# A change to a kernel

A Trainium2 kernel in Tile. Each change is traced through the code before it is run; then its result is given, and at the end why.

## The inputs

The reference program's inputs, by name, type and shape:

~~~text
x: float32 [1, 256, 1024]
ctx_4096: float32 [1, 4096, 1024]
L0_xattn_Wq: float32 [1536, 1024]
L0_xattn_Wk: float32 [384, 1024]
L0_xattn_Wv: float32 [384, 1024]
L0_xattn_Wo: float32 [1024, 1536]
L0_attn_w_q: float32 [1024, 1024]
L0_attn_w_k: float32 [1024, 1024]
L0_attn_w_v: float32 [1024, 1024]
L0_attn_w_out: float32 [1024, 1024]
L0_ffn_route_w: float32 [8, 1024]
L0_ffn_A: float32 [8, 16, 1024]
L0_ffn_Bw: float32 [8, 1024, 16]
L1_xattn_Wq: float32 [1024, 1024]
L1_xattn_Wk: float32 [1024, 256]
L1_xattn_Wv: float32 [1024, 256]
L1_xattn_Wo: float32 [1024, 1024]
L1_attn_Wq: float32 [1024, 1024]
L1_attn_Wk: float32 [1024, 256]
L1_attn_Wv: float32 [1024, 256]
L1_attn_Wo: float32 [1024, 1024]
L1_attn_cos: float32 [1024, 32]
L1_attn_sin: float32 [1024, 32]
L1_ffn_rmsnorm_weight: float32 [1024]
L1_ffn_Wg: float32 [2752, 1024]
L1_ffn_Wu: float32 [2752, 1024]
L1_ffn_Wd: float32 [1024, 2752]
~~~

## The kernel

This version passes the check below. Parts that the changes do not touch are left out, as marked.

~~~python
from contextlib import ExitStack
import concourse.bass as bass
import concourse.tile as tile
from concourse import mybir
from concourse.masks import make_identity
from concourse._compat import with_exitstack
F32 = mybir.dt.float32
F32R = mybir.dt.float32r
BF = mybir.dt.bfloat16
I32 = mybir.dt.int32
U32 = mybir.dt.uint32
AF = mybir.ActivationFunctionType
ALU = mybir.AluOpType
AX = mybir.AxisListType
PSUM = bass.MemoryType.PSUM
DRAM = bass.MemoryType.DRAM
D = 1024
NC8 = 8
Q = 256
# ... lines 20 to 22 left out
def f32(ap):
    return ap.bitcast(F32)
def plain(ap):
    return ap.bitcast(F32) if ap.dtype == F32R else ap
class K:
# ... lines 28 to 30 left out
    def load(self, dst, src):
        self.nc.sync.dma_start(out=plain(dst), in_=plain(src))
    def split(self, hi, lo, src, hi_eng="act", lo_eng="dve"):
# ... lines 34 to 40 left out
    def mm3(self, out, lh, ll, rh, rl, start, stop):
        mm = self.nc.tensor.matmul
        mm(out, lhsT=lh, rhs=rh, start=start, stop=False)
        mm(out, lhsT=lh, rhs=rl, start=False, stop=False)
        mm(out, lhsT=ll, rhs=rh, start=False, stop=stop)
def setup(k):
    nc, tc, ctx = k.nc, k.tc, k.ctx
    const = ctx.enter_context(tc.tile_pool(name="const", bufs=1))
    k.const = const
    k.ident = const.tile([128, 128], F32, name="ident")
# ... lines 51 to 54 left out
    k.st = {}
    k.dram = ctx.enter_context(tc.tile_pool(name="scratch", bufs=1, space=DRAM))
# ... lines 57 to 69 left out
def x_final(k, t, n):
    if n == 0:
        k.st[t] = k.const.tile([128, 2, 6], F32, tag=f"ln_st{t}", name=f"ln_st{t}", bufs=2)
# ... lines 73 to 83 left out
def transpose_split(k, ps, t, src, hi, lo, tag="ps"):
# ... lines 85 to 93 left out
def ln_transposed(k, sp, ps, xn, hi, lo, tag="ps"):
    for t in range(2):
        layernorm(k, sp, t, xn[:, t, :])
        transpose_split(k, ps, t, xn[:, t, :], hi, lo, tag)
# ... lines 98 to 100 left out
def l0_xattn(k):
# ... lines 102 to 111 left out
    with ExitStack() as ph:
        qp = ph.enter_context(tc.tile_pool(name="q0", bufs=1))
        qh = qp.tile([97, 16, Q], F32R, name="q0h")
        ql = qp.tile([96, 16, Q], F32R, name="q0l")
        with ExitStack() as pa:
            wst = pa.enter_context(tc.tile_pool(name="a_wst", bufs=3))
            cp = pa.enter_context(tc.tile_pool(name="a_ctx", bufs=2))
            wkp = pa.enter_context(tc.tile_pool(name="a_wk", bufs=1))
            wp = pa.enter_context(tc.tile_pool(name="a_w", bufs=1))
            op = pa.enter_context(tc.tile_pool(name="a_out", bufs=2))
            sm = pa.enter_context(tc.tile_pool(name="a_small", bufs=1))
# ... lines 123 to 129 left out
                p = ps.tile([128, 512], F32, tag="ps", name="q_ps")
# ... lines 131 to 166 left out
                    p = ps.tile([128, 512], F32, tag="ps", name="k_ps")
# ... lines 168 to 177 left out
            def max_row(j):
                mx = sm.tile([128, 8], F32, tag="mx", name="mx0", bufs=2)
# ... lines 180 to 183 left out
                        p = ps.tile([128, 512], F32, tag="ps", name="mt_ps")
# ... lines 185 to 189 left out
                p = ps.tile([128, 512], F32, tag="ps", name="mt_ps")
# ... lines 191 to 221 left out
                    p = ps.tile([128, 512], F32, tag="ps", name="v_ps")
# ... lines 223 to 231 left out
            kvw = kv_weights()
# ... lines 233 to 247 left out
            xn = cp.tile([128, 2, D], F32, tag="craw", name="xn")
# ... lines 249 to 264 left out
        with ExitStack() as pb:
            op = pb.enter_context(tc.tile_pool(name="b_o", bufs=1))
            wop = pb.enter_context(tc.tile_pool(name="b_wo", bufs=1))
            pp = pb.enter_context(tc.tile_pool(name="b_p", bufs=4))
# ... lines 269 to 273 left out
            sc = float(1.0 / 96.0 ** 0.5)
            parts = [(0, 9), (9, 9), (18, 8), (26, 8)]
            part_of = {t0 + i: n for n, (t0, c) in enumerate(parts) for i in range(c)}
            def kv_load(j, n):
# ... lines 278 to 283 left out
                for dst, src in ((kh[:, :c * 128], k0h[j, :, t0 * 128:(t0 + c) * 128]), (kl[:, :c * 128], k0l[j, :, t0 * 128:(t0 + c) * 128]),
                                 (vh[:, :c, :], v0h[j, :, t0:t0 + c, :]), (vl[:, :c, :], v0l[j, :, t0:t0 + c, :])):
                    q.dma_start(out=plain(dst), in_=plain(src))
                return kh, kl, vh, vl
            def scores(j, st, kv):
                kh, kl, vh, vl = kv
                c0 = (st - parts[part_of[st]][0]) * 128
# ... lines 291 to 297 left out
                eh = pp.tile([128, 2, 512], F32R, tag="eh", name="eh")
                e = pp.tile([128, 2, 512], F32, tag="e", name="e", bufs=2)
                el = pp.tile([128, 2, 512], F32R, tag="el", name="el")
                nc.scalar.activation(eh, p, AF.Exp, scale=sc)
                nc.scalar.activation(e, p, AF.Exp, scale=sc)
                nc.vector.tensor_tensor(el, e, f32(eh), ALU.subtract)
                return eh, el
            def av(o, st, kv, e):
                kh, kl, vh, vl = kv
                eh, el = e
                i = st - parts[part_of[st]][0]
                for u in range(2):
                    nc.tensor.matmul(o[:97, u, :], lhsT=vh[:, i, :], rhs=eh[:, u, :], start=st == 0, stop=False)
                    nc.tensor.matmul(o[:96, u, :], lhsT=vl[:, i, :], rhs=eh[:, u, :], start=False, stop=False)
                    nc.tensor.matmul(o[:97, u, :], lhsT=vh[:, i, :], rhs=el[:, u, :], start=False, stop=st == NT - 1)
            def wo_load(j, n):
                raw = wop.tile([128, 3, 512], F32, tag="wor", name="wor", bufs=1)
                k.load(raw, ap["wo0"][j][:, :, n * 512:(n + 1) * 512])
                wh = wop.tile([128, 3, 512], F32R, tag="woh", name="woh", bufs=2)
                wl = wop.tile([128, 3, 512], F32R, tag="wol", name="wol", bufs=2)
                k.split(wh, wl, raw, lo_eng="pool")
                return wh, wl
            def finish(j, o, ws):
                os_ = op.tile([97, 4, Q], F32, tag="os", name="os")
                nc.scalar.copy(os_.rearrange("p h q -> p (h q)"), o[:97].rearrange("p u q -> p (u q)"))
                yield
                d = psx.tile([128, 512], F32, tag="x", name="den")
                for c in range(8):
                    nc.tensor.transpose(d[:, c:c + 1], os_[96:97, c // 2, (c % 2) * 128:(c % 2 + 1) * 128], k.ident[96:97, 96:97])
# ... lines 327 to 329 left out
                at = op.tile([128, 3, Q], F32, tag="at", name="at")
                for u in range(2):
                    b = psx.tile([128, 512], F32, tag="x", name="bc")
                    for c in range(4):
                        nc.tensor.matmul(b[:96, c * 128:(c + 1) * 128], lhsT=rc[:, 4 * u + c:4 * u + c + 1].to_broadcast([128, 96]),
                                         rhs=k.ident, start=True, stop=True)
                    for v in range(2):
                        h = 2 * u + v
                        for r0 in (0, 32, 64):
                            c, r1 = divmod(96 * h + r0, 128)
                            nc.vector.tensor_tensor(at[r1:r1 + 32, c, :], os_[r0:r0 + 32, h, :], b[r0:r0 + 32, v * Q:(v + 1) * Q], ALU.mult)
                        yield
                ah = op.tile([128, 3, Q], F32R, tag="ah", name="ah")
                al = op.tile([128, 3, Q], F32R, tag="al", name="al")
                k.split(ah, al, at)
                yield
                for n in range(2):
                    wh, wl = ws[n]
                    for t in range(2):
                        p = psx.tile([128, 512], F32, tag="x", name="xo")
                        for c in range(3):
                            k.mm3(p, ah[:, c, t * 128:(t + 1) * 128], al[:, c, t * 128:(t + 1) * 128],
                                  wh[:, c, :], wl[:, c, :], c == 0, c == 2)
                        xs = k.x[:, t, n * 512:(n + 1) * 512]
                        nc.vector.tensor_tensor(xs, xs, p, ALU.add)
# ... lines 355 to 360 left out
            steps = [(j, st) for j in range(4) for st in range(NT)]
# ... lines 362 to 365 left out
            for n in range(len(steps) + 2):
                if n < len(steps):
                    j, st = steps[n]
                    if (j, st) == (3, 0):
# ... lines 370 to 373 left out
                    kn = (j, part_of[st])
                    if kn not in kvs:
                        kvs[kn] = kv_load(*kn)
                    pend.append((j, st, kvs[kn], scores(j, st, kvs[kn])))
                if n >= 2:
# ... lines 379 to 383 left out
                    if pst in (18, 22):
                        wo.append(wo_load(pj, len(wo)))
# ... lines 386 to 393 left out
class SecondPass:
    def __init__(self, k, es):
        self.k, self.es = k, es
    def begin(self):
# ... lines 398 to 404 left out
        k.load(raw[:, :, :128], k.ap["wkb"][0])
        k.split(self.wkh, self.wkl, raw[:, :, :128], lo_eng="pool")
        raw = self.raw()
        k.load(raw, k.ap["wv1"][0])
        k.split(self.wvh, self.wvl, raw, lo_eng="pool")
# ... lines 410 to 416 left out
    def pieces(self, fp, fps):
        k, nc = self.k, self.k.nc
        for b in range(NB):
            s0 = b * BLK
            raw = self.raw()
            k.load(raw, k.ap["ctx"][b])
            ch, cl = [], []
            for u in range(4):
                h = fp.tile([128, 2, BLK], F32R, tag="f_ch", name="f_ch", bufs=6)
                l = fp.tile([128, 2, BLK], F32R, tag="f_cl", name="f_cl", bufs=6)
                k.split(h, l, raw[:, 2 * u:2 * u + 2, :], lo_eng="pool")
                ch.append(h)
                cl.append(l)
# ... lines 430 to 436 left out
            nc.scalar.copy(kf, p[:, :BLK])
            nc.scalar.copy(kh, kf)
            nc.gpsimd.tensor_tensor(kl, kf, f32(kh), ALU.subtract)
            k.load(k.k1h[128:256, s0:s0 + BLK], kh)
            k.load(k.k1l[128:256, s0:s0 + BLK], kl)
            v = fp.tile([128, 2, 8, 32], F32, tag="f_v", name="f_v", bufs=2)
            for t in range(2):
                p = fps.tile([128, 512], F32, tag="fps", name="f_vps")
                for c in range(8):
                    yield
                    k.mm3(p[:, :256], ch[c // 2][:, c % 2, t * 128:(t + 1) * 128], cl[c // 2][:, c % 2, t * 128:(t + 1) * 128],
                          self.wvh[:, c, :], self.wvl[:, c, :], c == 0, c == 7)
                nc.scalar.copy(v[:, t], p[:, :256].rearrange("p (g d) -> p g d", g=8))
            for t in range(2):
                k.load(k.v1[:, :, 2 * b + t, :].rearrange("g p d -> p g d"), v[:, t])
def proj(k, ps, xh, xl, t, wh, wl, n):
    p = ps.tile([128, 512], F32, tag="ps", name="proj")
    for c in range(8):
        k.mm3(p[:, :n], xh[:, c, t * 128:(t + 1) * 128], xl[:, c, t * 128:(t + 1) * 128], wh[:, c, :], wl[:, c, :], c == 0, c == 7)
    return p[:, :n]
def weights(k, wp, src, n=256, lo_eng="both"):
    raw = wp.tile([128, 8, n], F32, tag="w_raw", name="w_raw", bufs=2)
    k.load(raw, src)
    wh = wp.tile([128, 8, n], F32R, tag="w_hi", name="w_hi", bufs=2)
    wl = wp.tile([128, 8, n], F32R, tag="w_lo", name="w_lo", bufs=2)
    for u in range(2):
# ... lines 463 to 473 stand in the diff
        if c % 2:
            x_final(k, t, c // 2)
def masks(k):
    nc = k.nc
    k.identb = k.const.tile([128, 128], BF, name="identb")
    nc.vector.tensor_copy(k.identb, k.ident)
    z = k.const.tile([128, 128], F32, name="mask_f")
    nc.gpsimd.memset(z, 0.0)
# ... lines 482 to 516 stand in the diff
    for n in range(3):
        p = ps.tile([128, 4, 128], F32, tag="ps", name="pt")
        for i in range(4):
            nc.tensor.transpose(p[:, i], pr[:, i, n * 128:(n + 1) * 128], k.ident)
        if n == 1:
# ... lines 522 to 528 stand in the diff
        mm(o[r0:r0 + d, c0 + 128:c0 + 256], lhsT=v[:, 0, :], rhs=pt[:, 1, i], start=True, stop=False)
        mm(o[r0:r0 + d, c0 + 128:c0 + 256], lhsT=v[:, 1, :], rhs=pt[:, 2, i], start=False, stop=True)
class Later:
    def __init__(self, lag):
        self.lag, self.held = lag, []
    def add(self, f):
        self.held.append(f)
        if len(self.held) > self.lag:
            self.run()
    def run(self):
        f = self.held.pop(0)
        if f is not None:
            f()
    def flush(self):
        while self.held:
            self.run()
def rope(k, sp, p, d, cs, pairs):
    nc = k.nc
    n = 256 // d
    pv = p.rearrange("p (h d) -> p h d", d=d)
    a = sp.tile([128, n, d], F32, tag="r_a", name="r_a", bufs=2)
    b = sp.tile([128, n, d], F32, tag="r_b", name="r_b", bufs=2)
    r = sp.tile([128, 256], F32, tag="r_o", name="r_o", bufs=2 if d == 64 else 4)
    nc.vector.tensor_tensor(a, pv, cs[:, 0, :].unsqueeze(1).to_broadcast([128, n, d]), ALU.mult)
    for to, fr in pairs:
        nc.vector.tensor_tensor(b[:, :, to], pv[:, :, fr], cs[:, 1, to].unsqueeze(1).to_broadcast([128, n, d // 2]), ALU.mult)
    nc.gpsimd.tensor_tensor(r, a.rearrange("p h d -> p (h d)"), b.rearrange("p h d -> p (h d)"), ALU.add)
    return r
def l0_attn(k, wp, sp, ps):
    nc, ap = k.nc, k.ap
    xn = sp.tile([128, 2, D], F32, tag="xn", name="xn1")
    xh = sp.tile([128, 8, Q], F32R, tag="xh", name="xh1")
    xl = sp.tile([128, 8, Q], F32R, tag="xl", name="xl1")
    ln_transposed(k, sp, ps, xn, xh, xl)
    cs = sp.tile([128, 2, 2, 64], F32, name="cs0")
    k.load(cs, ap["rope0"])
    qT = sp.tile([128, 8, Q], F32, tag="qT", name="qT")
    kT = sp.tile([128, 8, Q], F32, tag="kT", name="kT")
    v = sp.tile([128, 2, D], F32, tag="xn", name="v0")
    ah = sp.tile([128, 8, Q], F32R, tag="xh", name="ah1")
    al = sp.tile([128, 8, Q], F32R, tag="xl", name="al1")
    pairs = ((slice(0, 64, 2), slice(1, 64, 2)), (slice(1, 64, 2), slice(0, 64, 2)))
    later = Later(1)
    def rows(dst, g, t, r):
        def turn():
            p = ps.tile([128, 2, 128], F32, tag="ps", name="qt")
            for u in range(2):
                nc.tensor.transpose(p[:, u], r[:, u * 128:(u + 1) * 128], k.ident)
            nc.scalar.copy(dst[:, 2 * g:2 * g + 2, t * 128:(t + 1) * 128], p)
        return turn
    for g in range(4):
        for nm, dst in (("wq2", qT), ("wk2", kT)):
            wh, wl = weights(k, wp, ap[nm][g])
            for t in range(2):
                later.add(rows(dst, g, t, rope(k, sp, proj(k, ps, xh, xl, t, wh, wl, 256), 64, cs[:, t], pairs)))
        wh, wl = weights(k, wp, ap["wv2"][g])
        for t in range(2):
# ... lines 586 to 606 stand in the diff
    values(*last)
    out_proj(k, ps, wp, ap["wo2"], ah, al)
def l0_ffn(k, wp, sp, ps):
    nc, ap = k.nc, k.ap
    mm = nc.tensor.matmul
    ra = sp.tile([128, 8, 136], F32, tag="c_pt", name="ra", bufs=2)
    k.load(ra, ap["ra"])
    bw = sp.tile([128, D], F32, tag="kT", name="bw")
    k.load(bw, ap["bw"])
    it = sp.tile([128, 8], F32, name="it")
    nc.gpsimd.iota(it, pattern=[[1, 8]], base=0, channel_multiplier=0, allow_small_or_imprecise_dtypes=True)
    xn = sp.tile([128, 2, D], F32, tag="xn", name="xn2")
    xt = sp.tile([128, 8, Q], F32, tag="qT", name="xt2")
    ln_transposed(k, sp, ps, xn, xt, None)
    whT = sp.tile([128, 2, 128], F32, name="whT")
    for t in range(2):
        p = ps.tile([128, 512], F32, tag="ps", name="ra_ps")
        for c in range(8):
            mm(p[:, :136], lhsT=xt[:, c, t * 128:(t + 1) * 128], rhs=ra[:, c, :], start=c == 0, stop=c == 7)
        lg = sp.tile([128, 136], F32, tag="lg", name="lg", bufs=2)
        nc.scalar.copy(lg, p[:, :136])
# ... lines 628 to 634 left out
        nc.vector.tensor_scalar(rw, it, fi, m8[:, 0:1], ALU.is_equal, ALU.mult)
        wh = sp.tile([128, 8, 16], F32, tag="wh", name="wh", bufs=2)
        nc.vector.tensor_tensor(wh, lg[:, 8:136].rearrange("p (e r) -> p e r", r=16),
                                rw.unsqueeze(2).to_broadcast([128, 8, 16]), ALU.mult)
        p = ps.tile([128, 512], F32, tag="ps", name="wh_ps")
        nc.tensor.transpose(p[:, :128], wh.rearrange("p e r -> p (e r)"), k.ident)
        nc.scalar.copy(whT[:, t, :], p[:, :128])
        for n in range(2):
            p = ps.tile([128, 512], F32, tag="ps", name="bw_ps")
            mm(p, lhsT=whT[:, t, :], rhs=bw[:, n * 512:(n + 1) * 512], start=True, stop=True)
            xs = k.x[:, t, n * 512:(n + 1) * 512]
            nc.vector.tensor_tensor(xs, xs, p, ALU.add)
            x_final(k, t, n)
class L1Cross:
    NS = CTX // 128
    def __init__(self, k, es):
        self.k = k
        tc = k.tc
        self.qp = es.enter_context(tc.tile_pool(name="d_q", bufs=1))
        self.psm = es.enter_context(tc.tile_pool(name="d_psm", bufs=2, space=PSUM))
        self.psx = es.enter_context(tc.tile_pool(name="d_psx", bufs=1, space=PSUM))
        self.qs = self.qp.tile([97, 8, 4, Q], F32R, name="qs")
        self.kst = []
        self.ks = {}
        for i in range(2):
            self.new_kst(self.qp)
    def new_kst(self, pool):
        t = pool.tile([97, CTX], F32R, name=f"kst{len(self.kst)}")
        self.k.nc.gpsimd.memset(f32(t[96:97, :]), 1.0)
        self.kst.append(t)
    def keys(self, g):
        k = self.k
        kk = self.kst[g % 3]
        for r0, src in ((0, k.k1h), (32, k.k1l), (64, k.k1h)):
            k.load(kk[r0:r0 + 32, :], src[32 * g:32 * g + 32, :])
        self.ks[g] = kk
    def queries(self):
        k, nc, qs = self.k, self.k.nc, self.qs
        with ExitStack() as e2:
            sp = e2.enter_context(k.tc.tile_pool(name="d_x", bufs=1))
            ps = e2.enter_context(k.tc.tile_pool(name="d_xps", bufs=2, space=PSUM))
            xn = sp.tile([128, 2, D], F32, name="xn3")
            xh = sp.tile([128, 8, Q], F32R, name="xh3")
            xl = sp.tile([128, 8, Q], F32R, name="xl3")
            ln_transposed(k, sp, ps, xn, xh, xl)
            for g in range(8):
                wh, wl = weights(k, sp, k.ap["wq3"][g], 128)
                p = ps.tile([128, 512], F32, tag="ps", name="q_ps")
                for c in range(8):
                    k.mm3(p[:, :Q], wh[:, c, :], wl[:, c, :], xh[:, c, :], xl[:, c, :], c == 0, c == 7)
                for j in range(4):
                    pj = p[32 * j:32 * j + 32, :Q]
                    nc.scalar.copy(qs[0:32, g, j, :], pj)
                    nc.vector.tensor_tensor(qs[64:96, g, j, :], pj, f32(qs[0:32, g, j, :]), ALU.subtract)
                nc.vector.tensor_copy(qs[32:64, g, :, :], f32(qs[0:32, g, :, :]))
    def maxima(self, g):
        k, nc, qs = self.k, self.k.nc, self.qs
        part = self.qp.tile([128, 8, 8], F32, tag="part", name="part", bufs=2)
        for jt in range(8):
            j, t = divmod(jt, 2)
            for sb in range(8):
                p = self.psm.tile([128, 512], F32, tag="ps", name="mx_ps")
                nc.tensor.matmul(p, lhsT=qs[0:96, g, j, t * 128:(t + 1) * 128], rhs=self.ks[g][0:96, sb * 512:(sb + 1) * 512],
                                 start=True, stop=True)
                nc.vector.tensor_reduce(part[:, jt, sb:sb + 1], p, AX.X, ALU.max)
                if jt < 7 or sb < 7:
                    yield
        mx = self.qp.tile([128, 8], F32, tag="mx", name="mx1", bufs=2)
        nc.vector.tensor_reduce(mx, part, AX.X, ALU.max)
        p = self.psx.tile([128, 512], F32, tag="x", name="mt")
        nc.tensor.transpose(p[:8, :128], mx, k.ident)
        mrow = self.qp.tile([8, 128], F32R, tag="mrow", name="mrow1", bufs=2)
        nc.vector.tensor_scalar(mrow, p[:8, :128], -1.0, None, ALU.mult)
        ms = k.dram.tile([8, 128], F32R, name=f"m_l1_{g}")
        k.load(ms, mrow)
        k.load(qs[96:97, g].rearrange("o j q -> o (j q)"), ms.rearrange("(o c) q -> o (c q)", o=1))
        yield
    def attention(self):
        k, nc, qs = self.k, self.k.nc, self.qs
        mm = nc.tensor.matmul
        sc = float(32.0 ** -0.5)
        NS = self.NS
        with ExitStack() as es:
            tc = k.tc
            pp = es.enter_context(tc.tile_pool(name="d_p", bufs=1, side="right"))
            wp = es.enter_context(tc.tile_pool(name="d_w", bufs=2, side="right"))
            pss = es.enter_context(tc.tile_pool(name="d_pss", bufs=2, space=PSUM, side="right"))
            pso = es.enter_context(tc.tile_pool(name="d_pso", bufs=1, space=PSUM, side="right"))
            self.new_kst(pp)
            vst = [pp.tile([128, NS, 33], F32, name=f"vst{i}") for i in range(2)]
            for v in vst:
                nc.gpsimd.memset(v[:, :, 32:33], 1.0)
            def values(g):
                vv = vst[g % 2]
                k.load(vv[:, :, 0:32], k.v1[g])
                return vv
            def wo_load(g):
                raw = wp.tile([128, D], F32, tag="wor", name="wor")
                k.load(raw, k.ap["wo3"][g])
                wh = wp.tile([128, D], F32R, tag="woh", name="woh")
                wl = wp.tile([128, D], F32R, tag="wol", name="wol")
                k.split(wh, wl, raw, lo_eng="pool")
                return wh, wl
            def finish(g, o, wh, wl):
                os_ = pp.tile([128, 512], F32, tag="os", name="os1")
                for u in range(2):
                    nc.scalar.copy(os_[64 * u:64 * u + 33], o[64 * u:64 * u + 33])
                yield
                rc = pp.tile([128, 8], F32, tag="rc", name="rc3")
                for u, pool, tag in ((0, self.psx, "x"), (1, self.psm, "ps")):
                    d = pool.tile([128, 512], F32, tag=tag, name="den3")
                    r = 64 * u + 32
                    for c in range(4):
                        nc.tensor.transpose(d[:, c:c + 1], os_[r:r + 1, c * 128:(c + 1) * 128], k.ident[r:r + 1, r:r + 1])
# ... lines 749 to 751 left out
                for t in range(2):
                    for j in range(4):
                        mm(b[32 * j:32 * j + 32, t * 128:(t + 1) * 128], lhsT=rc[:, 2 * j + t:2 * j + t + 1].to_broadcast([128, 32]),
                           rhs=k.ident, start=True, stop=True)
                at = pp.tile([128, Q], F32, tag="at", name="at")
                for j in range(4):
                    u, v = divmod(j, 2)
                    nc.vector.tensor_tensor(at[32 * j:32 * j + 32, :], os_[64 * u:64 * u + 32, v * Q:(v + 1) * Q],
                                            b[32 * j:32 * j + 32, :Q], ALU.mult)
                yield
                ah = pp.tile([128, Q], F32R, tag="ah", name="ah3")
                al = pp.tile([128, Q], F32R, tag="al", name="al3")
                k.split(ah, al, at)
                yield
                for t in range(2):
                    for n in range(2):
# ... lines 768 to 771 left out
                        k.mm3(p, ah[:, t * 128:(t + 1) * 128], al[:, t * 128:(t + 1) * 128],
                              wh[:, n * 512:(n + 1) * 512], wl[:, n * 512:(n + 1) * 512], True, True)
                        xs = k.x[:, t, n * 512:(n + 1) * 512]
                        nc.vector.tensor_tensor(xs, xs, p, ALU.add)
# ... lines 776 to 778 left out
            vv = values(0)
            fin = iter(())
            for g in range(8):
                kk = self.ks[g]
# ... lines 783 to 786 left out
                def av(st, e):
                    for u in range(2):
                        mm(o[64 * u:64 * u + 33, :], lhsT=vv[:, st, :], rhs=e[:, u, :], start=st == 0, stop=st == NS - 1)
                pend = []
                done = 0
                for st in range(0, NS + 2, 2):
                    new = []
                    for s_ in (st, st + 1) if st < NS else ():
                        p = pss.tile([128, 2, 512], F32, tag="s", name="s3")
                        for u in range(2):
                            mm(p[:, u, :], lhsT=kk[:, s_ * 128:(s_ + 1) * 128], rhs=qs[:, g, 2 * u:2 * u + 2, :], start=True, stop=True)
                        e = pp.tile([128, 2, 512], F32, tag="e", name="e3", bufs=4)
                        nc.scalar.activation(e, p, AF.Exp, scale=sc)
                        new.append((s_, e))
                        while done < min(64, 64 * (s_ - 1) / 26):
                            next(mu, None)
                            done += 1
                    for x in pend:
                        av(*x)
                    pend = new
                    if st:
                        next(fin, None)
                    if st == 20:
                        wo = wo_load(g)
                for _ in mu:
                    pass
                if g < 7:
                    vv = values(g + 1)
                fin = finish(g, o, *wo)
                next(fin)
            for _ in fin:
# ... lines 818 to 882 stand in the diff
    nc = k.nc
    s = pool.tile([128, n], F32, tag=tag + "_s", name=tag + "_s", bufs=2)
    r = pool.tile([128, n], F32, tag=tag + "_r", name=tag + "_r", bufs=2)
    nc.vector.tensor_scalar(s, am, 1.0 / 127.0, 1e-8, ALU.mult, ALU.max)
    nc.vector.reciprocal(r, s)
    return s, r
class QuantWeights:
    def __init__(self, k):
        self.k = k
        k.wgT = k.dram.tile([11, 128, 8, 256], BF, name="wgT")
        k.wuT = k.dram.tile([11, 128, 8, 256], BF, name="wuT")
        k.wdT = k.dram.tile([8, 128, 22, 128], BF, name="wdT")
        k.wsg = k.dram.tile([22 * 128], F32, name="wsg")
        k.wsu = k.dram.tile([22 * 128], F32, name="wsu")
        k.wsd = k.dram.tile([D], F32, name="wsd")
        k.magic = k.const.tile([128, 1], F32, name="magic")
        k.nc.vector.memset(k.magic, MAGIC)
        self.todo = []
        for src, dst, ws in (("wg", k.wgT, k.wsg), ("wu", k.wuT, k.wsu)):
            for i in range(11):
                self.todo.append(lambda src=src, dst=dst, ws=ws, i=i: self.up_pair(k.ap[src], dst, ws, i))
        for i in range(8):
            self.todo.append(lambda i=i: self.down_rows(k.ap["wd"], k.wdT, k.wsd, i))
# ... lines 906 to 908 left out
    def step(self):
        while True:
            if self.gen is None:
# ... lines 912 to 919 left out
    def between(self):
        while self.gen is not None:
# ... lines 922 to 925 left out
    def raw(self, src, n, w):
        t = self.pool.tile([128, D], F32, tag=self.tag, name="qw_raw")
        self.k.load(t[:n, :w], src)
# ... lines 929 to 931 left out
    def absmax(self, am, t, n, w):
        self.k.nc.vector.tensor_reduce(am[:n], t[:n, :w], AX.X, ALU.max, apply_absolute_value=True)
    def scales(self, am, n, dst):
        nc = self.k.nc
        s, r = self.tmp([128, 1], "s"), self.tmp([128, 1], "r")
        nc.vector.tensor_scalar(s[:n], am[:n], 1.0 / 127.0, 1e-8, ALU.mult, ALU.max)
        nc.vector.reciprocal(r[:n], s[:n])
        self.k.load(dst.rearrange("(p o) -> p o", o=1), s[:n])
        return r
    def ints(self, t, r, n, w, dst):
        nc = self.k.nc
        nb = (w + 127) // 128
        nc.scalar.activation(t[:n, :w], t[:n, :w], AF.Identity, bias=self.k.magic[:n], scale=r[:n])
        q = self.tmp([128, D], "q", BF, 3)
        if n < 128 or w < nb * 128:
            nc.gpsimd.memset(q, 0.0)
        nc.vector.tensor_scalar(q[:n, :w], t[:n, :w], MAGIC, None, ALU.subtract)
        nc.sync.dma_start_transpose(out=dst, in_=q[:, :nb * 128])
    def up_pair(self, src, dst, ws, i):
        qt = self.tmp([128, 8, 256], "t", BF)
        for u in range(2):
            r0 = i * 256 + u * 128
            n = min(128, II - r0)
            t = self.raw(src[r0:r0 + n, :], n, D)
            am = self.tmp([128, 1], "am")
            self.absmax(am, t, n, D)
            r = self.scales(am, n, ws[r0:r0 + n])
            yield
            self.ints(t, r, n, D, qt[:, :, u * 128:(u + 1) * 128])
            if u == 1:
                self.k.nc.sync.dma_start(out=dst[i], in_=qt)
            yield
    def down_rows(self, src, dst, ws, i):
        ams = self.tmp([128, 3], "am3")
        ts = []
        cols = [(c, min(D, II - c)) for c in range(0, II, D)]
        for n, (c, w) in enumerate(cols):
            ts.append(self.raw(src[i * 128:(i + 1) * 128, c:c + w], 128, w))
            self.absmax(ams[:, n:n + 1], ts[n], 128, w)
            yield
        am = self.tmp([128, 1], "am")
        self.k.nc.vector.tensor_reduce(am, ams, AX.X, ALU.max)
        r = self.scales(am, 128, ws[i * 128:(i + 1) * 128])
        for t, (c, w) in zip(ts, cols):
            qt = self.tmp([128, 8, 128], "t", BF)
            nb = (w + 127) // 128
            self.ints(t, r, 128, w, qt[:, :nb, :])
            self.k.nc.sync.dma_start(out=dst[i, :, c // 128:c // 128 + nb, :], in_=qt[:, :nb, :])
            yield
def quantize(k, pool, y, q, r):
    nc = k.nc
    nc.scalar.activation(y, y, AF.Identity, bias=k.magic, scale=r)
    nc.vector.tensor_scalar(q, y, MAGIC, None, ALU.subtract)
def ffn_consts(k, pool):
    def bc(src, n, name):
        t = pool.tile([128, n], F32, name=name)
        k.load(t, src[0:n].partition_broadcast(128))
        return t
# ... lines 990 to 996 stand in the diff
        mv = moments(k, sp, t)
# ... lines 998 to 1004 stand in the diff
        nc.vector.tensor_tensor(am, am, f, ALU.mult)
        st, r = scale_of(k, wgp, am, 1, "a5")
        nc.vector.tensor_tensor(r, r, f, ALU.mult)
# ... lines 1008 to 1014 stand in the diff
    return qT, s
# ... lines 1016 to 1024 stand in the diff
    ws = {}
# ... lines 1026 to 1033 stand in the diff
        c0 = c * 512
        n = min(512, II - c0)
        pg = ps.tile([128, 512], F32, tag="ps", name="pg")
        pu = ps.tile([128, 512], F32, tag="ps", name="pu")
        for i in range(2 * c, min(2 * c + 2, 11)):
            if i not in ws:
                up_weights(i)
            o = (i - 2 * c) * 256
            m = min(256, n - o)
            for w, p in zip(ws[i], (pg, pu)):
# ... lines 1044 to 1050 stand in the diff
        nc.vector.scalar_tensor_tensor(up[:, :n], pu[:, :n], s[t], wsu[:, c0:c0 + n], ALU.mult, ALU.mult)
        nc.scalar.activation(sg[:, :n], gt[:, :n], AF.Silu)
        hh = h[:, t, c0:c0 + n]
        nc.vector.tensor_tensor(hh, up[:, :n], sg[:, :n], ALU.mult)
        nc.vector.tensor_reduce(pm[:, t, c:c + 1], hh, AX.X, ALU.max, apply_absolute_value=True)
# ... lines 1056 to 1065 stand in the diff
    for t in range(2):
        am2 = sp.tile([128, 1], F32, tag="am6", name="am6", bufs=2)
        nc.vector.tensor_reduce(am2, pm[:, t], AX.X, ALU.max)
        s2, r2 = scale_of(k, sp, am2, 1, "b5")
        for c in range(6):
            c0 = c * 512
            n = min(512, II - c0)
            quantize(k, sp, h[:, t, c0:c0 + n], hq[:, t, c0:c0 + n], r2)
            p = ps.tile([128, 4, 128], F32, tag="ps", name="ht5")
            nb = (n + 127) // 128
            for i in range(nb):
                m = min(128, n - i * 128)
                mm(p[:m, i], lhsT=hq[:, t, c0 + i * 128:c0 + i * 128 + m], rhs=k.identb, start=True, stop=True)
            for a, b, m in ((0, n // 128, 128), (n // 128, nb, n % 128)):
                if b > a:
                    nc.scalar.copy(hT[:m, 4 * c + a:4 * c + b, t * 128:(t + 1) * 128], p[:m, a:b])
        for n in range(2):
            p = ps.tile([128, 512], F32, tag="ps", name="dn")
            for i in range(22):
                m = min(128, II - i * 128)
                mm(p, lhsT=hT[:m, i, t * 128:(t + 1) * 128], rhs=wd[:m, 4 * n:4 * n + 4, i, :], start=i == 0, stop=i == 21)
            os_ = o[:, t, n * 512:(n + 1) * 512]
            nc.vector.scalar_tensor_tensor(os_, p, s2, wsd[:, n * 512:(n + 1) * 512], ALU.mult, ALU.mult)
            nc.vector.tensor_tensor(os_, os_, k.x[:, t, n * 512:(n + 1) * 512], ALU.add)
            k.load(out[t * 128:(t + 1) * 128, n * 512:(n + 1) * 512], os_)
@with_exitstack
def kernel_body(ctx, tc, ap, out, upto=9):
# ... lines 1093 to 1099 left out
    with ExitStack() as tail:
        with ExitStack() as ec:
            with ef:
                second = k.second.blocks()
                with ExitStack() as es:
                    wp = es.enter_context(tc.tile_pool(name="c_w", bufs=1))
                    sp = es.enter_context(tc.tile_pool(name="c_sb", bufs=1))
                    ps = es.enter_context(tc.tile_pool(name="c_ps", bufs=2, space=PSUM))
                    if upto > 0:
                        l0_attn(k, wp, sp, ps)
                    if upto > 1:
                        l0_ffn(k, wp, sp, ps)
# ... lines 1112 to 1120 left out
            if upto > 3:
                ew = ExitStack()
                wp = ew.enter_context(tc.tile_pool(name="e_w", bufs=1, side="right"))
                kvw = [weights(k, wp, ap[n][0], lo_eng="pool") for n in ("wk4", "wv4")]
            if upto > 2:
                cross.attention()
        if upto > 3:
            wgp = tail.enter_context(tc.tile_pool(name="e_wg", bufs=1))
            ps = tail.enter_context(tc.tile_pool(name="e_ps", bufs=4, space=PSUM))
            with tc.tile_pool(name="e_sb", bufs=1) as sp:
                l1_attn(k, wp, sp, ps, kvw)
                if upto > 4:
                    rw, *consts = ffn_consts(k, wgp)
                    qT, s = ffn_input(k, sp, wgp, ps, rw)
            ew.close()
            if upto > 4:
                wgp2 = tail.enter_context(tc.tile_pool(name="e_wg2", bufs=1, side="right"))
                with tc.tile_pool(name="e_f", bufs=1) as sp:
                    l1_ffn(k, wgp, wgp2, sp, ps, consts, qT, s, out)
# ... lines 1140 to 1142 left out
def pack(inputs):
# ... lines 1144 to 1156 left out
    f["wo0"] = np.ascontiguousarray(a["L0_xattn_Wo"].T.reshape(4, 3, 128, D).transpose(0, 2, 1, 3))
# ... lines 1158 to 1166 left out
    ra = np.concatenate([a["L0_ffn_route_w"], a["L0_ffn_A"].reshape(128, D)], axis=0)
    f["ra"] = chunks(ra.T, 136)[0]
    f["bw"] = np.ascontiguousarray(a["L0_ffn_Bw"].transpose(0, 2, 1).reshape(128, D))
    f["wq3"] = chunks(a["L1_xattn_Wq"], 128)
    f["wo3"] = np.ascontiguousarray(a["L1_xattn_Wo"].reshape(8, 128, D))
    for n, m in (("wq4", "Wq"), ("wk4", "Wk"), ("wv4", "Wv"), ("wo4", "Wo")):
        f[n] = chunks(a["L1_attn_" + m], 256)
    f["cos1"] = np.ascontiguousarray(a["L1_attn_cos"][:Q])
    f["sin1"] = np.ascontiguousarray(a["L1_attn_sin"][:Q])
# ... lines 1176 to 1179 left out
def kernel(**inputs):
# ... lines 1181 to 1188 left out
    out = nc.dram_tensor("out_0_dram", (Q, D), F32, kind="ExternalOutput").ap()
# ... lines 1190 to 1192 left out
    return r.results[0]["out_0_dram"].reshape(1, Q, D)
~~~

## The check

Each version is built for the chip and then run in the instruction-level simulator with its race detector on. The run must end, and the outputs must be finite and agree with the reference within bounds. A version can fail by a data race, a semaphore race, a deadlock, NaN or inf, wrong values, a read of memory that it has not written, or a refusal by the build. The simulator fills memory that was never written with NaN and refuses most reads of bytes that still belong to an earlier tile. Tile gives a tile its slot at its first write; tiles of one tag take their slots in the order in which the code first writes them, while other ready work may be reordered; a deadlock over slots is found when the kernel is built.

## Change 1, to the kernel above

~~~diff
--- before.py
+++ after.py
@@ -463,11 +463,11 @@
         v = slice(4 * u, 4 * u + 4)
         k.split(wh[:, v], wl[:, v], raw[:, v], lo_eng=("pool", "dve")[u] if lo_eng == "both" else lo_eng)
     return wh, wl
-def out_proj(k, ps, wp, src, ah, al):
+def out_proj(k, ps, wp, src, ah, al, lo_eng="pool"):
     ws = {}
     for c, t in ((0, 0), (0, 1), (1, 0), (1, 1), (2, 0), (3, 0), (2, 1), (3, 1)):
         if c not in ws:
-            ws[c] = weights(k, wp, src[c], lo_eng="pool")
+            ws[c] = weights(k, wp, src[c], lo_eng=lo_eng)
         p = proj(k, ps, ah, al, t, *ws[c], 256)
         xs = k.x[:, t, c * 256:(c + 1) * 256]
         k.nc.vector.tensor_tensor(xs, xs, p, ALU.add)
@@ -482,35 +482,32 @@
     nc.gpsimd.affine_select(z, z, pattern=[[-1, 128]], compare_op=ALU.is_ge, fill=-1e30, base=0, channel_multiplier=1)
     k.maskb = k.const.tile([128, 128], BF, name="maskb")
     nc.vector.tensor_copy(k.maskb, z)
-def causal_softmax(k, sp, ps, heads, sc):
+def causal_softmax(k, sp, ps, score, sc):
     nc = k.nc
-    mm = nc.tensor.matmul
     mx = sp.tile([128, 2, 4], F32, tag="c_mx", name="c_mx", bufs=2)
     nb = sp.tile([128, 2, 4], F32, tag="c_nb", name="c_nb", bufs=2)
     sm = sp.tile([128, 2, 4], F32, tag="c_sm", name="c_sm", bufs=2)
     pr = sp.tile([128, 4, 384], F32, tag="c_p", name="c_p", bufs=2)
     ss = []
-    for i, (q, kk, v) in enumerate(heads):
-        s = ps.tile([128, 384], F32, tag="s", name="sc", bufs=4)
+    for u in range(2):
+        s = ps.tile([128, 2, 2, 256], F32, tag="s", name="sc", bufs=2)
         ss.append(s)
-        for n, (t, kt) in enumerate(((0, 0), (1, 0), (1, 1))):
-            dst = s[:, n * 128:(n + 1) * 128]
-            mm(dst, lhsT=q[:, t * 128:(t + 1) * 128], rhs=kk[:, kt * 128:(kt + 1) * 128], start=True, stop=t != kt)
-            if t == kt:
-                mm(dst, lhsT=k.identb, rhs=k.maskb, start=False, stop=True)
-        nc.vector.tensor_reduce(mx[:, 0, i:i + 1], s[:, 0:128], AX.X, ALU.max)
-        nc.vector.tensor_reduce(mx[:, 1, i:i + 1], s[:, 128:384], AX.X, ALU.max)
-    nc.vector.tensor_scalar(nb, mx, -sc, None, ALU.mult)
-    for i, s in enumerate(ss):
-        nc.scalar.activation(pr[:, i, 0:128], s[:, 0:128], AF.Exp, bias=nb[:, 0, i:i + 1], scale=sc, accum_out=sm[:, 0, i:i + 1])
-        nc.scalar.activation(pr[:, i, 128:384], s[:, 128:384], AF.Exp, bias=nb[:, 1, i:i + 1], scale=sc, accum_out=sm[:, 1, i:i + 1])
+        for i in range(2):
+            score(2 * u + i, s[:, i])
+        for t in range(2):
+            nc.vector.tensor_reduce(mx[:, t, 2 * u:2 * u + 2], s[:, :, t, :128 * (t + 1)], AX.X, ALU.max)
+        nc.vector.tensor_scalar(nb[:, :, 2 * u:2 * u + 2], mx[:, :, 2 * u:2 * u + 2], -sc, None, ALU.mult)
+    for i in range(4):
+        for t in range(2):
+            nc.scalar.activation(pr[:, i, 128 * t:128 + 256 * t], ss[i // 2][:, i % 2, t, :128 * (t + 1)], AF.Exp,
+                                 bias=nb[:, t, i:i + 1], scale=sc, accum_out=sm[:, t, i:i + 1])
     rc = sp.tile([128, 2, 4], F32, tag="c_rc", name="c_rc", bufs=2)
     nc.vector.reciprocal(rc, sm)
     for i in range(4):
         nc.vector.tensor_scalar(pr[:, i, 0:128], pr[:, i, 0:128], rc[:, 0, i:i + 1], None, ALU.mult)
         nc.vector.tensor_scalar(pr[:, i, 128:384], pr[:, i, 128:384], rc[:, 1, i:i + 1], None, ALU.mult)
     return pr
-def causal_values(k, sp, ps, heads, pr, avd):
+def causal_values(k, sp, ps, vs, pr, avd):
     nc = k.nc
     mm = nc.tensor.matmul
     pt = sp.tile([128, 3, 4, 128], F32, tag="c_pt", name="c_pt", bufs=2)
@@ -522,7 +519,7 @@
             nc.vector.tensor_copy(pt[:, n], p)
         else:
             nc.scalar.copy(pt[:, n], p)
-    for i, (q, kk, v) in enumerate(heads):
+    for i, v in enumerate(vs):
         o, r0, c0 = avd(i)
         d = v.shape[2]
         mm(o[r0:r0 + d, c0:c0 + 128], lhsT=v[:, 0, :], rhs=pt[:, 0, i], start=True, stop=True)
@@ -586,21 +583,24 @@
             nc.scalar.copy(v[:, t, g * 256:(g + 1) * 256], proj(k, ps, xh, xl, t, wh, wl, 256))
             later.add(None)
     later.flush()
-    def heads(g):
-        hs = []
-        for i in range(4):
-            h = 4 * g + i
-            r0 = 64 * (h % 2)
-            hs.append((qT[r0:r0 + 64, h // 2, :], kT[r0:r0 + 64, h // 2, :], v[:, :, h * 64:(h + 1) * 64]))
-        return hs
+    def score(g, i, s):
+        h = 4 * g + i
+        r0 = 64 * (h % 2)
+        q, kk = qT[r0:r0 + 64, h // 2, :], kT[r0:r0 + 64, h // 2, :]
+        for t, kt in ((0, 0), (1, 0), (1, 1)):
+            dst = s[:, t, kt * 128:(kt + 1) * 128]
+            nc.tensor.matmul(dst, lhsT=q[:, t * 128:(t + 1) * 128], rhs=kk[:, kt * 128:(kt + 1) * 128], start=True, stop=t != kt)
+            if t == kt:
+                nc.tensor.matmul(dst, lhsT=k.identb, rhs=k.maskb, start=False, stop=True)
     def values(g, pr):
         ot = ps.tile([128, 2, 256], F32, tag="ps", name="ot")
-        causal_values(k, sp, ps, heads(g), pr, lambda i: (ot.rearrange("p u q -> p (u q)"), 64 * (i % 2), 256 * (i // 2)))
+        vs = [v[:, :, h * 64:(h + 1) * 64] for h in range(4 * g, 4 * g + 4)]
+        causal_values(k, sp, ps, vs, pr, lambda i: (ot.rearrange("p u q -> p (u q)"), 64 * (i % 2), 256 * (i // 2)))
         nc.scalar.copy(ah[:, 2 * g:2 * g + 2, :], ot)
         nc.vector.tensor_tensor(al[:, 2 * g:2 * g + 2, :], ot, f32(ah[:, 2 * g:2 * g + 2, :]), ALU.subtract)
     last = None
     for g in range(4):
-        pr = causal_softmax(k, sp, ps, heads(g), 0.125)
+        pr = causal_softmax(k, sp, ps, lambda i, s: score(g, i, s), 0.125)
         if last is not None:
             values(*last)
         last = (g, pr)
@@ -818,65 +818,62 @@
                 pass
 def l1_attn(k, wp, sp, ps, kvw):
     nc, ap = k.nc, k.ap
-    xn = sp.tile([128, 2, D], F32, tag="xn", name="xn4")
     xh = sp.tile([128, 8, Q], F32R, tag="xh", name="xh4")
     xl = sp.tile([128, 8, Q], F32R, tag="xl", name="xl4")
-    ln_transposed(k, sp, ps, xn, xh, xl)
-    cs = sp.tile([128, 2, 2, 32], F32, name="cs1")
-    k.load(cs[:, :, 0, :], ap["cos1"].rearrange("(t p) d -> p t d", p=128))
-    k.load(cs[:, :, 1, :], ap["sin1"].rearrange("(t p) d -> p t d", p=128))
-    nc.vector.tensor_scalar(cs[:, :, 1, 0:16], cs[:, :, 1, 0:16], -1.0, None, ALU.mult)
-    pairs = ((slice(0, 16), slice(16, 32)), (slice(16, 32), slice(0, 16)))
-    qT = sp.tile([128, 8, Q], F32, tag="qT", name="qT4")
-    kT = sp.tile([128, 8, Q], F32, tag="kT", name="kT4")
+    qs = sp.tile([96, 32, Q], F32R, tag="qs", name="qs4")
+    ks = sp.tile([96, 8, Q], F32R, tag="ks", name="ks4")
     v = sp.tile([128, 2, 256], F32, name="v4")
-    later = Later(2)
-    def key_rows(t, r):
-        rr = sp.tile([128, 8, 4, 32], F32, tag="rr", name="rr", bufs=2)
-        nc.vector.tensor_copy(rr, r.rearrange("p (g d) -> p g d", g=8).unsqueeze(2).to_broadcast([128, 8, 4, 32]))
-        def turn():
-            for u in range(2):
-                p = ps.tile([128, 4, 128], F32, tag="ps", name="kt4")
-                for i in range(4):
-                    nc.tensor.transpose(p[:, i], rr[:, 4 * u + i].rearrange("p j d -> p (j d)"), k.ident)
-                nc.scalar.copy(kT[:, 4 * u:4 * u + 4, t * 128:(t + 1) * 128], p)
-        return turn
-    def query_rows(g, t, r):
-        def turn():
-            p = ps.tile([128, 2, 128], F32, tag="ps", name="qt4")
-            for u in range(2):
-                nc.tensor.transpose(p[:, u], r[:, u * 128:(u + 1) * 128], k.ident)
-            nc.scalar.copy(qT[:, 2 * g:2 * g + 2, t * 128:(t + 1) * 128], p)
-        return turn
-    wh, wl = kvw[0]
-    for t in range(2):
-        later.add(key_rows(t, rope(k, sp, proj(k, ps, xh, xl, t, wh, wl, 256), 32, cs[:, t], pairs)))
-    wh, wl = kvw[1]
-    for t in range(2):
-        nc.scalar.copy(v[:, t, :], proj(k, ps, xh, xl, t, wh, wl, 256))
-        later.add(None)
-    for g in range(4):
-        wh, wl = weights(k, wp, ap["wq4"][g])
+    with k.tc.tile_pool(name="e_proj", bufs=1) as pp:
+        xn = pp.tile([128, 2, D], F32, tag="xn", name="xn4")
+        ln_transposed(k, pp, ps, xn, xh, xl)
+        cs = pp.tile([128, 2, 2, 32], F32, name="cs1")
+        k.load(cs[:, :, 0, :], ap["cos1"].rearrange("(t p) d -> p t d", p=128))
+        k.load(cs[:, :, 1, :], ap["sin1"].rearrange("(t p) d -> p t d", p=128))
+        nc.vector.tensor_scalar(cs[:, :, 1, 0:16], cs[:, :, 1, 0:16], -1.0, None, ALU.mult)
+        pairs = ((slice(0, 16), slice(16, 32)), (slice(16, 32), slice(0, 16)))
+        later = Later(2)
+        def rows(w, t, dst, his, lo):
+            r = rope(k, pp, proj(k, ps, xh, xl, t, *w, 256), 32, cs[:, t], pairs).rearrange("p (h d) -> p h d", d=32)
+            st = pp.tile([128, 8, 3, 32], F32R, tag="st", name="st", bufs=3)
+            nc.vector.tensor_copy(st[:, :, his, :], r.unsqueeze(2).to_broadcast([128, 8, 2, 32]))
+            nc.gpsimd.tensor_tensor(st[:, :, lo, :], r, f32(st[:, :, 0, :]), ALU.subtract)
+            def turn():
+                for u in range(2):
+                    p = ps.tile([128, 4, 128], F32, tag="ps", name="st_t")
+                    for i in range(4):
+                        nc.tensor.transpose(p[:96, i], f32(st[:, 4 * u + i]).rearrange("p s d -> p (s d)"), k.ident)
+                    nc.scalar.copy(dst[:, 4 * u:4 * u + 4, t * 128:(t + 1) * 128], p[:96])
+            later.add(turn)
         for t in range(2):
-            later.add(query_rows(g, t, rope(k, sp, proj(k, ps, xh, xl, t, wh, wl, 256), 32, cs[:, t], pairs)))
-    later.flush()
+            rows(kvw[0], t, ks, slice(0, 3, 2), 1)
+        for t in range(2):
+            nc.scalar.copy(v[:, t, :], proj(k, ps, xh, xl, t, *kvw[1], 256))
+            later.add(None)
+        for c in range(4):
+            w = weights(k, wp, ap["wq4"][c])
+            for t in range(2):
+                rows(w, t, qs[:, 8 * c:8 * c + 8], slice(0, 2), 2)
+        later.flush()
     ah = sp.tile([128, 8, Q], F32R, tag="xh", name="ah4")
     al = sp.tile([128, 8, Q], F32R, tag="xl", name="al4")
-    def heads(g):
-        return [(qT[32 * j:32 * j + 32, g, :], kT[32 * j:32 * j + 32, g, :], v[:, :, g * 32:(g + 1) * 32]) for j in range(4)]
-    def values(g, pr):
-        ot = ps.tile([128, 256], F32, tag="ps", name="ot4")
-        causal_values(k, sp, ps, heads(g), pr, lambda i: (ot, 32 * i, 0))
-        nc.scalar.copy(ah[:, g, :], ot)
-        nc.vector.tensor_tensor(al[:, g, :], ot, f32(ah[:, g, :]), ALU.subtract)
-    last = None
-    for g in range(8):
-        pr = causal_softmax(k, sp, ps, heads(g), float(32.0 ** -0.5))
-        if last is not None:
-            values(*last)
-        last = (g, pr)
-    values(*last)
-    out_proj(k, ps, wp, ap["wo4"], ah, al)
+    def score(g, i, s):
+        for t in range(2):
+            nc.tensor.matmul(s[:, t], lhsT=qs[:, 4 * g + i, t * 128:(t + 1) * 128], rhs=ks[:, g, :], start=True, stop=False)
+            nc.tensor.matmul(s[:, t, t * 128:(t + 1) * 128], lhsT=k.identb, rhs=k.maskb, start=False, stop=True)
+    with k.tc.tile_pool(name="e_att", bufs=1) as pp:
+        def values(g, pr):
+            ot = ps.tile([128, 256], F32, tag="ps", name="ot4")
+            causal_values(k, pp, ps, [v[:, :, g * 32:(g + 1) * 32]] * 4, pr, lambda i: (ot, 32 * i, 0))
+            nc.scalar.copy(ah[:, g, :], ot)
+            nc.vector.tensor_tensor(al[:, g, :], ot, f32(ah[:, g, :]), ALU.subtract)
+        last = None
+        for g in range(8):
+            pr = causal_softmax(k, pp, ps, lambda i, s: score(g, i, s), float(32.0 ** -0.5))
+            if last is not None:
+                values(*last)
+            last = (g, pr)
+        values(*last)
+    out_proj(k, ps, wp, ap["wo4"], ah, al, "both")
 MAGIC = 12582912.0
 II = 2752
 def scale_of(k, pool, am, n, tag):
@@ -990,7 +987,7 @@
     return bc(k.ap["rmsw"], D, "rmsw_b"), bc(k.wsg, II, "wsg_b"), bc(k.wsu, II, "wsu_b"), bc(k.wsd, D, "wsd_b")
 def ffn_input(k, sp, wgp, ps, rw):
     nc = k.nc
-    q = sp.tile([128, 2, D // 2], F32, tag="kT", name="q5").bitcast(BF)
+    q = sp.tile([128, 2, D // 2], F32, tag="ks", name="q5").bitcast(BF)
     qT = wgp.tile([128, 8, Q], BF, name="qT5")
     s = []
     for t in range(2):
@@ -998,7 +995,7 @@
         ms = sp.tile([128, 1], F32, tag="ms5", name="ms5", bufs=2)
         nc.vector.tensor_scalar(ms, mv[:, 1:2], 1.0 + 1e-6, None, ALU.mult)
         f = rsqrt(k, sp, ms, 1e-11)
-        y = sp.tile([128, D], F32, tag="qT", name="y5")
+        y = sp.tile([128, D], F32, tag="qs", name="y5")
         nc.vector.scalar_tensor_tensor(y, k.x[:, t, :], mv[:, 0:1], rw, ALU.subtract, ALU.mult)
         am = sp.tile([128, 1], F32, tag="am5", name="am5", bufs=2)
         nc.vector.tensor_reduce(am, y, AX.X, ALU.max, apply_absolute_value=True)
@@ -1008,7 +1005,7 @@
         s.append(st)
         for g in range(2):
             quantize(k, sp, y[:, g * 512:(g + 1) * 512], q[:, t, g * 512:(g + 1) * 512], r)
-            p = ps.tile([128, 4, 128], F32, tag="s", name="qt5", bufs=4)
+            p = ps.tile([128, 4, 128], F32, tag="s", name="qt5", bufs=2)
             for c in range(4):
                 nc.tensor.matmul(p[:, c], lhsT=q[:, t, (4 * g + c) * 128:(4 * g + c + 1) * 128], rhs=k.identb, start=True, stop=True)
             nc.scalar.copy(qT[:, 4 * g:4 * g + 4, t * 128:(t + 1) * 128], p)
@@ -1016,9 +1013,8 @@
 def l1_ffn(k, wgp, wgp2, sp, ps, consts, qT, s, out):
     nc, ap = k.nc, k.ap
     mm = nc.tensor.matmul
-    EARLY = 4
-    early = sp.tile([128, 22, 512], F32, tag="wd", name="early")
-    wd = None
+    EARLY = 5
+    early = sp.tile([128, 11264], F32, tag="wd", name="early")
     wsg, wsu, wsd = consts
     h = sp.tile([128, 2, II], F32, name="h5")
     pm = sp.tile([128, 2, 6], F32, name="pm5")
@@ -1026,8 +1022,8 @@
     def up_weights(i):
         ws[i] = []
         for src, tag in ((k.wgT, "wg"), (k.wuT, "wu")):
-            first, n = (wgp2, 2) if i in (4, 5) else (wgp, 4)
-            w = first.tile([128, 8, 256], BF, tag=tag, name=tag + "5", bufs=n)
+            pool, n = (wgp2, 5) if 2 <= i < 7 or i == 10 else (wgp, 2)
+            w = pool.tile([128, 8, 256], BF, tag=tag, name=tag + "5", bufs=n)
             nc.sync.dma_start(out=w, in_=src[i])
             ws[i].append(w)
     def gate_up(u, c, t):
@@ -1044,7 +1040,7 @@
                 for d in range(8):
                     mm(p[:, o:o + m], lhsT=qT[:, d, t * 128:(t + 1) * 128], rhs=w[:, d, :m], start=d == 0, stop=d == 7)
         if u < EARLY:
-            gt, up, sg = (early[:, 3 * u + x] for x in range(3))
+            gt, up, sg = (early[:, (3 * u + x) * 512:(3 * u + x + 1) * 512] for x in range(3))
         else:
             gt, up, sg = (sp.tile([128, 512], F32, tag=x, name=x, bufs=2) for x in ("gt", "up", "sg"))
         nc.vector.scalar_tensor_tensor(gt[:, :n], pg[:, :n], s[t], wsg[:, c0:c0 + n], ALU.mult, ALU.mult)
@@ -1056,10 +1052,11 @@
     order = [(0, 0), (1, 0), (0, 1), (1, 1), (2, 0), (2, 1), (3, 0), (3, 1), (4, 0), (5, 0), (4, 1), (5, 1)]
     for n, (c, t) in enumerate(order):
         gate_up(n, c, t)
+        if n == EARLY:
+            wd = sp.tile([128, 11264], F32, tag="wd", name="wd").bitcast(BF).rearrange("p (r i d) -> p r i d", r=8, i=22)
         if n >= EARLY:
-            if wd is None:
-                wd = sp.tile([128, 22, 512], F32, tag="wd", name="wd").bitcast(BF).rearrange("p i (r d) -> p r i d", r=8)
-            nc.sync.dma_start(out=wd[:, n - 4], in_=k.wdT[n - 4])
+            for r in range(n - EARLY, n - EARLY + 1 if n < 11 else 8):
+                nc.sync.dma_start(out=wd[:, r], in_=k.wdT[r])
     hq = sp.tile([128, 2, II], BF, name="hq")
     hT = sp.tile([128, 22, Q], BF, name="hT")
     o = sp.tile([128, 2, D], F32, name="o5")
~~~

### Trace

1. Hunks in order.
- `out_proj` gains `lo_eng`, passed to `weights`.
- `causal_softmax`: four `[128, 384]` PSUM tiles (tag "s", bufs=4) become two `[128, 2, 2, 256]` tiles (bufs=2). Scores come from a callback; the maxima and `nb` are taken per pair.
- `causal_values` takes the list `vs`.
- `l0_attn`: `score` and `vs` replace `heads`.
- `l1_attn`: new `qs` [96,32,256] and `ks` [96,8,256] F32R, new pools "e_proj" and "e_att", staging tile `st` with bufs=3, and hi/lo scores with K=96.
- `ffn_input`: tags "ks" and "qs"; `qt5` has bufs=2.
- `l1_ffn`: EARLY=5, flat `early`, weight slots 2 in `wgp` and 5 in `wgp2`, and a new `wd` layout and load order.

2. PSUM size. A score tile is 2*2*256*4 = 4096 B, two banks; two slots take 4 banks, as four one-bank slots did. In `l1_attn`, "ps" has 4 slots, so 4+4 = 8 banks. `qt5` needs 2 KiB in a 4 KiB slot. `s[:, i]` is exactly one bank, so no matmul output crosses a bank.

3. Do the L0 groups clear each other's bits? For (0,0) the score matmul starts and the mask matmul follows at once with start=False on the same 128 columns. (1,0) is one matmul with start and stop. (1,1) starts, then its mask follows. The Trainium skill's PSUM page says a first matmul clears bits, not data, over the whole bank. Every group is complete before the next start, so the earlier sums stay. For t=0 columns 128:256 are unwritten, and both readers use `:128 * (t + 1)`, which is 0:128.

4. L1 groups. For t=0, 256 columns start, then the mask adds onto 0:128. For t=1, columns 256:512 of the bank start and the mask adds onto their upper 128. Row block 1 sees keys 0:128 unmasked and 128:256 under the diagonal mask, which is right. Columns 0:128 of t=1 never get a matmul with stop=True. Does that matter? The PSUM page says `last_mm` behaves as flag 0; the data is written and the bits are set. What the check would make of it is not shown.

5. Softmax indices. The `mx[:, t, 2u:2u+2]` output is [128,2] and the input is [128,2,128(t+1)] reduced along X. `nb` covers the same pair for both t. `pr[:, i, 128*t:128+256*t]` gives 0:128 at t=0 and 128:384 at t=1; the input widths are 128 and 256. `sm[:, t, i]` fills all 8 entries before `reciprocal`. Each score tile is released by its exps, which need only that group's maxima, so no slot cycle forms. DVE and ACT readers of one bank are ordered by Tile's bank tracking, and ACT also needs `nb`.

6. Names in L0. `values` reads the outer `v` without assigning it; `vs` holds heads 4g to 4g+3, as `heads` did. The lambda `score(g, i, s)` is called inside the same trip, so late binding of `g` is harmless. `mm` vanished only from `causal_softmax`, which no longer uses it; `causal_values` still defines it.

7. L1 staging. Keys: `slice(0, 3, 2)` puts hi at 0 and 2, lo at 1. Queries: hi at 0 and 1, lo at 2. The K=96 dot product is hi*hi + hi*lo + lo*hi, the three terms that `mm3` keeps. Shapes: `st[:, :, his, :]` is [128,8,2,32], equal to the broadcast source. The lo subtraction is on GpSimd with SBUF operands only, and reads slot 0, which is hi in both cases. All 96 columns are written before the transpose.

8. Transposes: in [128,96], out `p[:96, i]` [96,128], four per bank. The copy from `p[:96]` [96,4,128] goes to `dst[:, 4u:4u+4, ...]` of the same shape and writes F32R, so the matmul operands have a rounding producer. Query head 8c+m lies at index 8c+m; `score` uses 4g+i with key head g. That is the old head mapping, and `[v group g]*4` agrees.

9. Can `st` slots lock? With `Later(2)`: K0, K1 held; the two None entries after the V projections run K0 and K1; q0 and q1 push out the Nones; q2 is the third `st`, then q0 runs. At q3's first write live tiles are q1, q2: three slots suffice. `turn` closes over locals of `rows`, so each has its own `st`, `dst` and `t`. `later.flush()` precedes the exit of "e_proj", and every tile of "e_att" is used inside its `with`.

10. Reused tags. `q5` (4 KiB, 128 partitions) shares the "ks" slot (8 KiB), and `y5` shares "qs" (32 KiB). A slot is sized to the maximum, and an allocation with fewer partitions still reserves its bytes on all 128. Attention finishes with both before the first write in `ffn_input`.

11. Weight slots in `l1_ffn`. `wgp` holds 0, 1, 7, 8, 9; `wgp2` holds 2-6 and 10. Tiles 0, 1 are last read at n=2. Tile 7 comes at n=6 into the slot of 0; at n=8 tile 8 takes the slot of 1, and tile 9 that of 7, last read at n=7. Tile 10 at n=9 takes the slot of 2, last read at n=3. Tiles 8, 9 and 10 remain to n=11. No first write waits for a later reader.

12. `early`: last slice at u=4, x=2 is 7168:7680 of 11264. `wd` is created after `gate_up(5)`, which uses the separate `gt/up/sg` tiles, so `early` has no later reader. Loads: n=5 to 10 give r=0 to 5, n=11 gives 6 and 7. The bitcast gives 22528 = 8*22*128 elements; `wd[:, r]` is [128,22,128] like `wdT[r]`. The down matmul reads [m,4,128], 512 columns.

13. Space in `l1_ffn`, bytes per partition. "e_f": wd 45056, h 22016, hq 11008, hT 11264, o 8192, gt/up/sg 12288, sum 109824. `wgp`: constants 30208, qT 4096, weights 16384, sum 50688. `wgp2`: 40960. Together 201472. Visible const: x 8192 (its tile line is unprinted), ident 512, identb 256, maskb 256, mask_f 512, sum 9728, giving 211200. Small tiles, rounded to 32 B each, are pm 64, six in "e_f" 192, four in `wgp` 128, magic 32 and `ln_st` 256: 211872 against about 212,800. That leaves about 950 B. Coarser padding of the small tiles would eat this margin, and some constants lie in left-out lines, so this stays a real exposure but not a shown overflow.

14. Space in L1 attention. `e_sb` is 8+8+32+8+2 = 58 KiB. "e_proj" adds about 26 (xn 8, st 9, rope 8, cs 0.5) and "e_att" about 24, never together. With "e_w" 48, `wgp` about 50 and const about 10, some 192 KiB; it fits.

15. Weighing. No fault was followed to failure. The riskiest new accesses are the K=96 reads of `qs` and `ks`, closed by the copy `dst[:, 4 * u:4 * u + 4, ...]` over all 96 rows, and the first write of `wd`, closed by `if n == EARLY` after the last use of `early`. The remaining doubt is the thin space margin of step 13, a build refusal if it fails. The forecast is a pass.

Verdict before the run: it passes the check (chance of passing: 79 in 100).

### Result

The version passed the check.

## Why change 1 passed

A near version deadlocked:

~~~text
DeadlockException: Deadlock detected!
Tile wg5_18532 (needed by I-18533, InstDMACopy from kernel.py::1027) is waiting for a slot of tag 'wg' of pool 'e_wg' (bufs=2); all of that tag's slots are held by wg5_18481, wg5_18501.
Tile wu5_18534 (needed by I-18535, InstDMACopy from kernel.py::1027) is waiting for a slot of tag 'wu' of pool 'e_wg' (bufs=2); all of that tag's slots are held by wu5_18483, wu5_18503.
If the tiles on a line above must be live at the same time, raise bufs= for their tag or give some of them another tag.
  line 1187, in kernel: with tile.TileContext(nc) as tc:
~~~

From that version to this one:

~~~diff
--- before.py
+++ after.py
@@ -1023,5 +1023,5 @@
         ws[i] = []
         for src, tag in ((k.wgT, "wg"), (k.wuT, "wu")):
-            pool, n = (wgp2, 5) if 2 <= i < 7 else (wgp, 2)
+            pool, n = (wgp2, 5) if 2 <= i < 7 or i == 10 else (wgp, 2)
             w = pool.tile([128, 8, 256], BF, tag=tag, name=tag + "5", bufs=n)
             nc.sync.dma_start(out=w, in_=src[i])
~~~

The tightest place is the slots of tags "wg" and "wu" in `l1_ffn`. `order` runs (4,0), (5,0), (4,1), (5,1) as n = 8 to 11. Blocks 8 and 9 are loaded at n=8 and read again at n=10. Block 10 is loaded at n=9, between those reads.

`wgp` has two slots per tag. In the near version it also serves block 10, while 8 and 9 hold both. Freeing one needs the n=10 matmuls. They write PSUM tiles of tag "ps", and tiles of one tag are first written in code order, so they come after the first writes of the n=9 tiles, which need block 10. That is the cycle. The message fits: `wg5_18532` waits on tag 'wg' of pool 'e_wg' (bufs=2), held by `wg5_18481` and `wg5_18501`, likely blocks 10, 8 and 9; 'wu' repeats it.

Here `or i == 10` sends block 10 to `wgp2`, whose five slots held 2 to 6. It takes the slot of block 2, last read at n=3 by (1,1). Blocks 7, 8 and 9 reuse the slots of 0, 1 and 7, last read at n=2, 2 and 7.

The deciding rule, from the stated slot behaviour and the message: a first write needs a slot whose last reader is not held behind that tile's own reader, as it is here by the first writes of tag "ps" in code order.

The trace in hindsight. The forecast was right, and step 11 decided it: it placed block 10 in the slot of 2, "last read at n=3", and so closed the real risk. One phrase there is false: "Tiles 8, 9 and 10 remain to n=11". Blocks 8 and 9 are last read at n=10 by (4,1); only block 10 is read at n=11. The conclusion stands. Step 15 did not name this slot as a riskiest access, though the near version deadlocks on it. The sums of step 13 recount to 211872 and about 950 B; they leaned on the unprinted `x` tile and did not count other left-out constants. The pass settles that space fits and that the missing stop flag of step 4 is accepted by the checker; it settles nothing about the chip.

To carry over. When a change redistributes weight tiles over pools and blocks are read twice in an interleaved order, list for each load which slot it takes and the last reader of the tile there, and check that this reader comes before the new tile's own first reader.
